# A change to a kernel

A Trainium2 kernel in raw Bass. Each change is traced through the code before it is run; then its result is given, and at the end why.

## The inputs

From the reference program:

~~~python
kernel_name = 'mk_seq_postln_d1_jaxref_r8_9094c1'
~~~

The reference program's inputs, by name, type and shape:

~~~text
L0_attn_x: float32 [2, 512, 512]
L0_attn_in_proj_w: float32 [18560, 512]
L0_attn_conv_w: float32 [10240, 1, 4]
L0_attn_conv_b: float32 [10240]
L0_attn_dt_bias: float32 [128]
L0_attn_A_log: float32 [128]
L0_attn_D: float32 [128]
L0_attn_norm_w: float32 [8192]
L0_attn_out_proj_w: float32 [512, 8192]
L0_ffn_lora_A: float32 [8, 16, 512]
L0_ffn_lora_B: float32 [8, 512, 16]
L0_ffn_W: float32 [512, 512]
L0_ffn_bias: float32 [512]
L0_ffn_lora_weights: float32 [8]
~~~

## The kernel

This version passes the check below. Parts that the changes do not touch are left out, as marked.

~~~python
import concourse.bass as bass
from concourse import mybir
from contextlib import ExitStack
F32 = mybir.dt.float32
F32R = mybir.dt.float32r
ALU = mybir.AluOpType
ACT = mybir.ActivationFunctionType
AX = mybir.AxisListType
P = 128
BATCH, SEQ, HID = 2, 512, 512
TOK = BATCH * SEQ
KC = HID // P
HEADS, HD, NST, GROUPS, TAPS = 128, 64, 128, 8, 4
INTER = HEADS * HD
CHUNKS = TOK // P
CPB = CHUNKS // BATCH
UNITS = 2 * GROUPS
UH = HEADS // UNITS
UT = UH * HD // P
GW = INTER // GROUPS
EPS = 1e-5
TILE_GATE, TILE_HS, TILE_B, TILE_C, TILE_DT = 0, INTER // P, 2 * INTER // P, 2 * INTER // P + GROUPS, 2 * INTER // P + 2 * GROUPS
WORK = [
# ... lines 24 to 29 left out
FIRST = [("DT", 0, (0, 1)), ("B", 0, (0, 1)), ("C", 0, (0, 1))] + [("H", j, (0, 1)) for j in range(UT)] \
# ... lines 31 to 33 left out
        self.kind, self.j, self.batches, self.n, self.item, self.e = kind, j, batches, n, item, e
def _tiles(work, e):
    out, n, item = [], 0, 0
    for step_e, chunk, (kind, j, batches) in work:
# ... lines 38 to 40 left out
_pro, PRE_TILES, PRE_ITEMS = _tiles([(1, 7, w) for w in FIRST], 1)
PROLOGUE = [t for _, _, t in _pro]
_all, GRP_TILES, GRP_ITEMS = _tiles([(e, c, w) for e in range(2) for c in range(8) for w in WORK[e][c]], 0)
STEP_TILES = [[[t for te, tc, t in _all if (te, tc) == (e, c)] for c in range(8)] for e in range(2)]
# ... lines 45 to 56 stand in the diff
def bcast(ap, at, n):
    dims = [list(d) for d in ap.ap]
    return bass.AP(tensor=ap.tensor, offset=ap.offset, ap=dims[:at] + [[0, n]] + dims[at:])
def mixer_ffn_kernel(nc, x_t, x_tok, w_t, unit_chan, group_chan, dt_bias, a_log, wo_t,
                     ffn_w, lora_a, lora_b, lora_w, ffn_bias, eye, upper, out):
    ctx = ExitStack()
    with ctx:
        def sb(name, shape, dt=F32):
            return ctx.enter_context(nc.sbuf_tensor(name, shape, dt))
        def sem(name):
            return ctx.enter_context(nc.semaphore(name))
        def pair(name):
            return [sem(f"{name}{i}") for i in range(2)]
        acum_d = nc.dram_tensor("acum_d", (HEADS, TOK), F32, kind="Internal").ap()
        eacum_d = nc.dram_tensor("eacum_d", (HEADS, TOK), F32, kind="Internal").ap()
        elast_d = nc.dram_tensor("elast_d", (HEADS, CHUNKS), F32, kind="Internal").ap()
        tok_d = nc.dram_tensor("tok_d", (P, UNITS, 3 * CHUNKS * UH), F32, kind="Internal").ap()
        x_hi, x_lo = sb("x_hi", [P, KC, TOK], F32R), sb("x_lo", [P, KC, TOK], F32R)
        hs = sb("hs", [P, 2, UT, TOK])
        gate = sb("gate", [P, BATCH, UT, SEQ])
        bT = sb("bT", [P, TOK])
        c_new = sb("c_new", [P, TOK])
        cT = sb("cT", [P, TOK])
# ... lines 80 to 92 stand in the diff
        g_hi, g_lo = sb("g_hi", [P, 2, UT, P], F32R), sb("g_lo", [P, 2, UT, P], F32R)
        state = sb("state", [P, UH, HD])
        acc = sb("acc", [P, CHUNKS, HID])
        half = sb("half", [P, CHUNKS, HID])
        sqs = sb("sqs", [P, CHUNKS, P])
# ... lines 98 to 112 left out
        d_skip = lambda uslot: uch[:, uslot, UT * (TAPS + 1):UT * (TAPS + 1) + UT]
        norm_w = lambda uslot, j: uch[:, uslot, UT * (TAPS + 2) + j:UT * (TAPS + 2) + j + 1]
        proj = [ctx.enter_context(nc.psum_tensor(f"proj{i}", [P, SEQ], F32)) for i in range(BANKS)]
        p_hid = ctx.enter_context(nc.psum_tensor("p_hid", [P, UH, HD], F32))
        p_yd = ctx.enter_context(nc.psum_tensor("p_yd", [P, UT, P], F32))
        p_st = ctx.enter_context(nc.psum_tensor("p_st", [P, 512], F32))
# ... lines 119 to 125 stand in the diff
        wo_hi_ready, wo_lo_ready = sem("wo_hi_ready"), sem("wo_lo_ready")
        proj_ready = sem("proj_ready")
        proj_free = [sem(f"proj_free{i}") for i in range(BANKS)]
        tap3_done, tap2_done, tap1_done = sem("tap3_done"), sem("tap2_done"), sem("tap1_done")
        hs_ready, b_ready, c_ready = sem("hs_ready"), sem("b_ready"), sem("c_ready")
        hid_ready, xdt_ready, xd_ready = sem("hid_ready"), sem("xdt_ready"), sem("xd_ready")
        cb_ready, cb_taken = sem("cb_ready"), sem("cb_taken")
        seg_ready, clamped, exp_ready, mix_ready = sem("seg_ready"), sem("clamped"), sem("exp_ready"), sem("mix_ready")
        yoff_ready, yoff_scaled = sem("yoff_ready"), sem("yoff_scaled")
        yd_ready, dskip_done, dh_ready, y_ready = sem("yd_ready"), sem("dskip_done"), sem("dh_ready"), sem("y_ready")
# ... lines 136 to 139 left out
        var_ready, var_taken, rs_ready = sem("var_ready"), sem("var_taken"), sem("rs_ready")
# ... lines 141 to 159 left out
        def step(g, e, c):
            return g * 16 + (8 * e + c)
        def carried(g, e, c):
            return g * 12 + (6 * e + 3 * (c // CPB) + c % CPB)
# ... lines 164 to 169 left out
        def tile_n(g, t):
            return t.n if g is None else g * GRP_TILES + (PRE_TILES + t.n)
# ... lines 172 to 178 left out
        def conv_n(g, t, i):
            if g is None:
                return sum(2 for s in PROLOGUE if s.kind in "BCH" and s.n < t.n) + i + 1
            before = sum(2 for s in LOOP_TILES if s.kind in "BCH" and s.n < t.n)
            return g * (2 * (2 * UT + 2)) + (2 * (UT + 2) + before + i + 1)
        def unit_of(g, t):
            if g is None:
                return 0
# ... lines 187 to 203 stand in the diff
        def groups(eng, body):
            body(0, False)
# ... lines 206 to 215 stand in the diff
            return 48 * g + (48 if t.e == 0 else 96)
        def free_w(eng, g, t):
            seq = PROLOGUE if g is None else LOOP_TILES
            k = t.n - 2
            if k >= 0:
                eng.wait_ge(proj_ready, item_n(g, seq[k], len(seq[k].batches) - 1) + 1)
            elif g is not None:
                if isinstance(g, int) and g == 0:
                    p = PROLOGUE[k]
                    eng.wait_ge(proj_ready, item_n(None, p, len(p.batches) - 1) + 1)
# ... lines 226 to 228 left out
        def load_unit(q, u, slot):
            q.dma_start(tok[:, slot].rearrange("p a b c -> p (a b c)"),
                         tok_d[:, bass.ds(u, 1), :].rearrange("p o n -> p (o n)")).then_inc(unit_loaded[slot], 16)
            src = elast_d[bass.ds(u * UH, UH), :].rearrange("a b -> (a b)")
            q.dma_start(elast[:, slot].rearrange("p a b -> p (a b)"),
                         bass.AP(tensor=src.tensor, offset=src.offset, ap=[[0, P], [1, UH * CHUNKS]])).then_inc(unit_loaded[slot], 16)
        def load_channels(q, u, slot):
            q.dma_start(uch[:, slot, :], unit_chan[bass.ds(u, 1)].rearrange("o p n -> p (o n)")).then_inc(unit_loaded[slot], 16)
        def load_group(q, g):
            q.dma_start(gch[:].rearrange("p a b -> p (a b)"),
                         group_chan[bass.ds(g, 1)].rearrange("o p n -> p (o n)")).then_inc(group_loaded, 16)
        def load_decay(q, g, e, c):
            wait(q, yd_ready, step(g, e, c) - 1)
            src = acum_d[bass.ds((2 * g + e) * UH, UH), c * P:(c + 1) * P]
# ... lines 243 to 251 stand in the diff
                             bass.AP(tensor=src.tensor, offset=src.offset,
# ... lines 253 to 288 stand in the diff
                elif t.kind in "BC":
                    at = {"B": TILE_B, "C": TILE_C}[t.kind] + (0 if g is None else g + 1)
                else:
                    at = (TILE_HS if t.kind == "H" else TILE_GATE) + unit_of(g, t) * UT + t.j
                return w_t[bass.ds(at, 1)].rearrange("o p n -> p (o n)")
# ... lines 294 to 307 stand in the diff
            with nc.allow_non_contiguous_dma(reason="one column per chunk, once"):
                sp.dma_start(elast_d.rearrange("h (c o) -> h c o", o=1),
                             sc[3].rearrange("p (c l) -> p c l", c=CHUNKS)[:, :, P - 1:P]).then_inc(acum_stored, 16)
            sp.wait_ge(dve_pre, 31)
            sp.dma_start(tok_d.rearrange("p u n -> p (u n)"),
                         tok_all.rearrange("p u q c h -> p (u q c h)")).then_inc(toks_stored, 16)
            sp.wait_ge(acum_stored, 48)
            sp.wait_ge(toks_stored, 16)
            for slot in range(2):
                sp.wait_ge(unit_loaded[slot], 16)
                load_unit(sp, slot, slot)
            load_decay(sp, 0, 0, 0)
# ... lines 320 to 337 stand in the diff
                             (bias_sb, bass.AP(tensor=ffn_bias.tensor, offset=0, ap=[[0, P], [1, HID]])),
                             (lw[:], lora_w)):
                sp.dma_start(dst, src).then_inc(ffn_loaded, 16)
            for t in range(CHUNKS):
                sp.wait_ge(ln_done, CHUNKS + t + 1)
                sp.dma_start(out[t], acc[:, t, :]).then_inc(stored, 16)
            sp.wait_ge(stored, 16 * CHUNKS)
        @block.tensor
        def _(pe):
            def project(g, t):
                n = tile_n(g, t)
                ws = wslot(g, t)
# ... lines 350 to 360 left out
            def front(g, e, c):
                u = 2 * g + e
                wait(pe, xdt_ready, step(g, e, c))
                if c == 0 or c == CPB:
                    pe.wait_ge(hs_ready, 8 * u + 8)
                for j in range(UT):
                    mm = nc.tensor.transpose(p_hid[:, 2 * j:2 * j + 2, :].rearrange("p a b -> p (a b)"),
                                             hs[:, e, j, c * P:(c + 1) * P], ident[:])
                mm.then_inc(hid_ready, 1)
                if e == 0:
                    if c % CPB == 0:
# ... lines 372 to 385 stand in the diff
                    pe.wait_ge(wo_lo_ready, (2 * g + e + 1) * UT)
                pe.wait_ge(ghi_ready, s + 1)
                pe.wait_ge(glo_ready, s + 1)
                if e == 0:
                    if c == 0:
                        wait(pe, out_summed, 8 * g)
                    else:
                        pe.wait_ge(half_saved, 8 * g + c)
                else:
                    if c == 0:
                        pe.wait_ge(half_saved, 8 * g + 8)
                    else:
                        pe.wait_ge(out_summed, 8 * g + c)
                sl = c % 2
                for j in range(UT):
                    nc.tensor.matmul(p_out[:], g_hi[:, sl, j, :], wo_hi[:, j, :], start=(j == 0), stop=False)
                    nc.tensor.matmul(p_out[:], g_hi[:, sl, j, :], wo_lo[:, j, :], start=False, stop=False)
                    mm = nc.tensor.matmul(p_out[:], g_lo[:, sl, j, :], wo_hi[:, j, :], start=False, stop=(j == UT - 1))
# ... lines 404 to 410 stand in the diff
            pe.wait_ge(x_lo_ready, 1)
            project(None, PROLOGUE[0])
            project(None, PROLOGUE[1])
# ... lines 414 to 429 left out
            def body(g, last):
                for e in range(2):
                    for c in range(8):
# ... lines 433 to 445 left out
                        wait(pe, y_ready, s)
# ... lines 447 to 450 left out
                        if c % CPB != CPB - 1:
                            pe.wait_ge(xd_ready, updates(g, e, c))
                            wait(pe, yoff_scaled, carried(g, e, c))
# ... lines 454 to 469 stand in the diff
                pe.wait_ge(ln_done, t + 1)
                if t >= 2:
# ... lines 472 to 492 left out
                    nc.tensor.matmul(fb[t % 2], yT[:, k, t * P:(t + 1) * P], ffn_w_sb[:, k, :], start=(k == 0), stop=False)
                nc.tensor.matmul(fb[t % 2], midT[:, t * P:(t + 1) * P], lora_b_sb, start=False, stop=True).then_inc(ffn_out, 1)
# ... lines 495 to 506 stand in the diff
                    cols = slice(b * SEQ, (b + 1) * SEQ)
                    if t.kind in ("G0", "G1"):
                        wait(act, gated, 8 * u if t.kind == "G1" else 8 * u - 4)
                        nc.scalar.activation(gate[:, b, t.j, :], src, ACT.Silu).then_inc(proj_free[bank(t, i)], 1)
                        continue
                    if t.kind == "H":
                        wait(act, gated, 8 * u - 8)
                        dst, w, bias = hs[:, us, t.j, cols], conv_w(us, t.j, 3), conv_w(us, t.j, 4)
                        act.wait_ge(unit_loaded[us], chan_count(g, t))
                    else:
                        k = "BC".index(t.kind)
                        if t.kind == "C":
                            wait(act, c_ready, 0 if g is None else 2 * g + 2)
                        dst, w, bias = (bT, c_new)[k][:, cols], gch[:, k, 3:4], gch[:, k, 4:5]
                        act.wait_ge(group_loaded, 16 if g is None else 16 * g + 32)
                    nc.scalar.activation(dst, src, ACT.Identity, scale=w, bias=bias).then_inc(tap3_done, 1)
            def silus(g, tiles):
                for t in tiles:
                    for i, b in enumerate(t.batches):
                        cols = slice(b * SEQ, (b + 1) * SEQ)
                        act.wait_ge(proj_free[bank(t, i)], bank_use(g, t, i))
                        if t.kind == "H":
                            v = hs[:, uslot_of(t), t.j, cols]
                            nc.scalar.activation(v, v, ACT.Silu).then_inc(hs_ready, 1)
                        elif t.kind == "B":
# ... lines 532 to 537 stand in the diff
            act.wait_ge(x_loaded, 16)
            nc.scalar.activation(x_hi[:].rearrange("p a b -> p (a b)"), x_raw.rearrange("p a b -> p (a b)"), ACT.Copy).then_inc(x_hi_ready, 1)
            split_hi(None, PROLOGUE[0])
            split_hi(None, PROLOGUE[1])
# ... lines 542 to 551 left out
            for c in range(CHUNKS):
                ins = nc.scalar.activation(v[:, c, :], a[:, c, :], ACT.Exp, scale=-1.0, bias=a[:, c, P - 1:P])
            ins.then_inc(act_pre, 1)
            nc.scalar.activation(sc[3], sc[2], ACT.Exp).then_inc(act_pre, 1)
# ... lines 556 to 563 stand in the diff
                if t.kind == "H":
# ... lines 565 to 570 stand in the diff
                    for c in range(8):
# ... lines 572 to 586 stand in the diff
                                             ACT.Copy).then_inc(ghi_ready, 1)
                        wait(act, sqs_ready, s)
                        nc.scalar.activation(ysq[:], y[:], ACT.Square).then_inc(sq_ready, 1)
                        o2, e2, c2 = after(ne, ncn)
                        if not (last and off + o2):
                            load_decay(act, g + (off + o2), e2, c2)
                            if c2 % CPB:
                                load_eac(act, g + (off + o2), e2, c2)
                        if c == 7 and not (last and e >= 0 and 2 * (GROUPS - 1) + e + 2 >= UNITS):
                            load_unit(act, 2 * g + (e + 2), e)
                            load_channels(act, 2 * g + (e + 2), e)
                        if e == 0 and c == 4 and not last:
# ... lines 599 to 614 stand in the diff
                            act.wait_ge(out_ready, step(g, 0, pc) + 1)
                            wait(act, out_added, 8 * g - 7 + pc)
                            nc.scalar.activation(half[:, pc, :], p_out[:], ACT.Copy).then_inc(half_saved, 1)
            groups(act, body)
            for t in range(CHUNKS):
                act.wait_ge(tail_T, t + 1)
                nc.scalar.activation(yT[:, :, t * P:(t + 1) * P], proj[t % 2][:].rearrange("p (k l) -> p k l", k=KC),
                                     ACT.Copy).then_inc(tail_copied, 1)
            for b in range(BATCH):
                act.wait_ge(lora_mid, b + 1)
                nc.scalar.activation(midT[:, b * SEQ:(b + 1) * SEQ], proj[b][:], ACT.Copy).then_inc(lora_copied, 1)
# ... lines 626 to 635 stand in the diff
                pool.wait_ge(xdt_ready, step(g, e, c) + 1)
                wait(pool, st_ready, updates(g, e, c) - 1)
                nc.gpsimd.tensor_tensor(xd[:], xdt[:, c % 2], bcast(tok[:, e, 2, c, :], 2, HD), ALU.mult).then_inc(xd_ready, 1)
            def segsum(g, e, c):
                pool.wait_ge(decay_loaded[c % 2], 16 * (8 * g + (4 * e + c // 2 + 1)))
# ... lines 641 to 676 stand in the diff
                            if nxt:
# ... lines 678 to 687 stand in the diff
                            inv_rms(g - 1, 7)
            def gate_y(g, e, c):
                pool.wait_ge(y_ready, step(g, e, c) + 1)
                if c == CPB:
                    for t in [t for t in LOOP_TILES if t.kind == "G1" and t.e == e]:
                        pool.wait_ge(proj_free[bank(t, 0)], bank_use(g, t, 0))
                elif c == 0:
                    tiles = [t for t in LOOP_TILES if t.kind == "G0" and t.e == 1 - e]
                    gg = g if e else g - 1
                    if isinstance(g, int) and g == 0 and e == 0:
                        gg, tiles = None, [t for t in PROLOGUE if t.kind == "G0"]
# ... lines 699 to 713 left out
        def _(dve):
            def tap(g, t, i, shift):
                b = t.batches[i]
                src = proj[bank(t, i)]
                if t.kind == "H":
                    dst, w = hs[:, uslot_of(t), t.j, b * SEQ:(b + 1) * SEQ], conv_w(uslot_of(t), t.j, TAPS - 1 - shift)
                else:
                    x = "BC".index(t.kind)
                    dst, w = (bT, c_new)[x][:, b * SEQ:(b + 1) * SEQ], gch[:, x, TAPS - 1 - shift:TAPS - shift]
                before = {1: tap3_done, 2: tap2_done, 3: tap1_done}[shift]
                done = {1: tap2_done, 2: tap1_done, 3: proj_free[bank(t, i)]}[shift]
                dve.wait_ge(before, conv_n(g, t, i))
                nc.vector.scalar_tensor_tensor(out=dst[:, shift:], in0=src[:, :SEQ - shift], scalar=w,
                                               in1=dst[:, shift:], op0=ALU.mult, op1=ALU.add).then_inc(done, 1)
            def conv(g, t):
                for i in range(len(t.batches)):
                    for shift in (1, 2, 3):
                        tap(g, t, i, shift)
            def clamp(g, e, c):
                dve.wait_ge(seg_ready, step(g, e, c) + 1)
                nc.vector.tensor_scalar(decay[:, c % 2], decay[:, c % 2], 0.0, None, ALU.min).then_inc(clamped, 1)
            def front(g, e, c):
                dve.wait_ge(hid_ready, step(g, e, c) + 1)
                nc.vector.tensor_tensor(xdt[:, c % 2], p_hid[:], bcast(tok[:, e, 1, c, :], 2, HD), ALU.mult).then_inc(xdt_ready, 1)
                if e == 0:
                    dve.wait_ge(cb_ready, 8 * g + c + 1)
                    wait(dve, mix_ready, step(g, 0, c) - 8 + 1)
                    nc.vector.tensor_tensor(cb[:, c, :], p_misc[:, 0:P], tri[:], ALU.mult)
                    nc.vector.tensor_copy(b_tok[:, c, :], p_misc[:, P:2 * P]).then_inc(cb_taken, 1)
                dve.wait_ge(exp_ready, step(g, e, c) + 1)
                dve.wait_ge(cb_taken, 8 * g + (c + 1 if e == 0 else 8))
                nc.vector.tensor_tensor(decay[:, c % 2], decay[:, c % 2], bcast(cb[:, c, :], 1, UH), ALU.mult).then_inc(mix_ready, 1)
            def add_out(g, c):
                dve.wait_ge(out_ready, step(g, 1, c) + 1)
                dve.wait_ge(half_saved, 8 * g + c + 1)
                nc.vector.tensor_tensor(half[:, c, :], half[:, c, :], p_out[:], ALU.add).then_inc(out_summed, 1)
                dve.wait_ge(var_ready, 8 * g + c + 1)
                wait(dve, rs_ready, 8 * g + c)
                nc.vector.tensor_scalar(var[:, c:c + 1], p_misc[:, 2 * P:2 * P + 1], 1.0 / GW, EPS, ALU.mult, ALU.add).then_inc(var_taken, 1)
# ... lines 753 to 767 left out
            for b in range(BATCH):
                dve.wait_ge(proj_ready, b + 1)
                ins = nc.vector.tensor_scalar(sc[0][:, b * SEQ:(b + 1) * SEQ], proj[b][:], small[:, 0:1], None, ALU.add)
# ... lines 771 to 786 left out
            for k in range(7):
                d = 1 << k
                src = sc[1 + k % 2].rearrange("p (c l) -> p c l", c=CHUNKS)
# ... lines 790 to 805 left out
            def body(g, last):
                for e in range(2):
                    for c in range(8):
                        s = step(g, e, c)
                        off, ne, ncn = after(e, c)
                        if c % CPB:
# ... lines 812 to 826 stand in the diff
                        dve.wait_ge(dh_ready, s + 1)
                        wait(dve, ghi_ready, s)
# ... lines 829 to 836 stand in the diff
                            if c % CPB:
                                dve.wait_ge(state_decayed, decays(g, e, c))
                                nc.vector.tensor_tensor(state[:], state[:], pst, ALU.add).then_inc(state_ready, 1)
# ... lines 840 to 860 stand in the diff
                        dve.wait_ge(sq_ready, s + 1)
                        sq_view = ysq[:].rearrange("p a b -> p b a")
                        if e == 0:
                            wait(dve, var_ready, 8 * g - 7 + c)
                            nc.vector.tensor_reduce(sqs[:, c, :], sq_view, AX.X, ALU.add).then_inc(sqs_ready, 1)
                        else:
                            wait(dve, sqs_ready, s)
# ... lines 868 to 875 stand in the diff
                            add_normed(g - 1, 7)
            groups(dve, body)
            add_out(GROUPS - 1, 7)
            add_normed(GROUPS - 1, 7)
            def ln_begin(n, t):
                wait(dve, ln_done, n - 1)
                wait(dve, bn_done, 2 * n)
# ... lines 883 to 913 left out
def kernel(L0_attn_x, L0_attn_in_proj_w, L0_attn_conv_w, L0_attn_conv_b, L0_attn_dt_bias, L0_attn_A_log, L0_attn_D,
# ... lines 915 to 923 left out
    conv = np.concatenate([lay(L0_attn_conv_w).reshape(-1, TAPS), lay(L0_attn_conv_b)[:, None]], axis=1)
# ... lines 925 to 946 left out
    ins = [nc.dram_tensor(k, a.shape, mybir.dt.from_np(a.dtype), kind="ExternalInput").ap() for k, a in arrays.items()]
# ... lines 948 to 951 left out
~~~

## The check

Each version is built for the chip and then run in the instruction-level simulator with its race detector on. The run must end, and the outputs must be finite and agree with the reference within bounds. A version can fail by a data race, a semaphore race, a deadlock, NaN or inf, wrong values, a read of memory that it has not written, or a refusal by the build. The simulator fills memory that was never written with NaN and refuses most reads of bytes that still belong to an earlier tile.

## Change 1, to the kernel above

~~~diff
--- before.py
+++ after.py
@@ -45,12 +45,7 @@
 LOOP_TILES = [t for _, _, t in _all]
 BANKS = 3
 assert PRE_ITEMS % BANKS == 0 and GRP_ITEMS % BANKS == 0 and GRP_TILES % 2 == 0
-GRP_RAWS = GRP_TILES + 2 * UT
-WO_AFTER = [STEP_TILES[e][1][0].n for e in range(2)]
-def raw_of(t):
-    return PRE_TILES + t.n + UT * sum(1 for n in WO_AFTER if n < t.n)
-def raw_of_wo(e, j):
-    return PRE_TILES + WO_AFTER[e] + 1 + UT * e + j
+WO_LOADS = [[STEP_TILES[e][0][0].n, STEP_TILES[e][1][0].n + 2] for e in range(2)]
 def wait(eng, sem, value):
     if not (isinstance(value, int) and value <= 0):
         eng.wait_ge(sem, value)
@@ -80,13 +75,13 @@
         b_tok = sb("b_tok", [P, CHUNKS, NST])
         cb = sb("cb", [P, CHUNKS, P])
         raw = sb("raw", [P, 2, 512])
+        wo_raw = sb("wo_raw", [P, 2, HID])
         w_hi, w_lo = sb("w_hi", [P, 2, KC, P], F32R), sb("w_lo", [P, 2, KC, P], F32R)
         wo_hi, wo_lo = sb("wo_hi", [P, UT, HID], F32R), sb("wo_lo", [P, UT, HID], F32R)
         decay = sb("decay", [P, 2, UH, P])
         eac = sb("eac", [P, 2, UT, P])
         xdt = sb("xdt", [P, 2, UH, HD])
         xd = sb("xd", [P, UH, HD])
-        yoff = sb("yoff", [P, UT, P])
         dh = sb("dh", [P, UT, P])
         y = sb("y", [P, UT, P])
         ysq = sb("ysq", [P, UT, P])
@@ -119,7 +114,7 @@
         p_out = ctx.enter_context(nc.psum_tensor("p_out", [P, HID], F32))
         p_misc = ctx.enter_context(nc.psum_tensor("p_misc", [P, 512], F32))
         x_loaded, cst_loaded, acc_loaded = sem("x_loaded"), sem("cst_loaded"), sem("acc_loaded")
-        raw_loaded, decay_loaded, eac_loaded = pair("raw_loaded"), pair("decay_loaded"), pair("eac_loaded")
+        raw_loaded, wo_loaded, decay_loaded, eac_loaded = pair("raw_loaded"), pair("wo_loaded"), pair("decay_loaded"), pair("eac_loaded")
         unit_loaded, group_loaded = pair("unit_loaded"), sem("group_loaded")
         x_hi_ready, x_lo_ready = sem("x_hi_ready"), sem("x_lo_ready")
         w_hi_ready, w_lo_ready = sem("w_hi_ready"), sem("w_lo_ready")
@@ -187,17 +182,14 @@
             return 2 * g + (t.e if t.kind == "G1" else t.e + 1)
         def uslot_of(t):
             return t.e if t.kind == "G1" else 1 - t.e
-        def raw_n(g, t):
-            return t.n if g is None else g * GRP_RAWS + raw_of(t)
-        def raw_slot(g, t):
-            return (t.n if g is None else raw_of(t)) % 2
         def wslot(g, t):
             return (t.n if g is None else PRE_TILES + t.n) % 2
         def tiles_of(e, c, last):
             return [t for t in STEP_TILES[e][c] if not (last and e == 1 and t.kind != "G1")]
         def split_after(e, c, i, last):
-            n = STEP_TILES[e][c][i].n + 1
-            off, t = (1, LOOP_TILES[0]) if n == len(LOOP_TILES) else (0, LOOP_TILES[n])
+            n = STEP_TILES[e][c][i].n + 2
+            off, t = divmod(n, GRP_TILES)
+            t = LOOP_TILES[t]
             if last and (off or (t.e == 1 and t.kind != "G1")):
                 return None
             return off, t
@@ -206,10 +198,10 @@
             with eng.Fori(1, GROUPS - 1) as g:
                 body(g, False)
             body(GROUPS - 1, True)
-        def raw_n0(g, t):
-            return t.n if g is None else raw_of(t)
-        def raw_round(g, n):
-            return n // 2 + 1 if g is None else g * (GRP_RAWS // 2) + (n // 2 + 1)
+        def raw_round(g, t):
+            return t.n // 2 + 1 if g is None else g * (GRP_TILES // 2) + ((PRE_TILES + t.n) // 2 + 1)
+        def wo_round(g, e, j):
+            return g * UT + (e * UT // 2 + j // 2 + 1)
         def chan_count(g, t):
             if g is None:
                 return 16
@@ -243,9 +235,8 @@
             q.dma_start(decay[:, c % 2], bass.AP(tensor=src.tensor, offset=src.offset,
                                                   ap=[[0, P], [TOK, UH], [1, P]])).then_inc(decay_loaded[c % 2], 16)
         def load_eac(q, g, e, c):
-            n = carried(g, e, c)
             slot = (carried(0, e, c) - 1) % 2
-            wait(q, yoff_scaled, n - 2)
+            wait(q, dh_ready, step(g, e, c) - 1)
             for h2 in range(2):
                 src = eacum_d[bass.ds((2 * g + e) * UH + h2, 1), c * P:(c + 1) * P]
                 q.dma_start(eac[h2 * HD:(h2 + 1) * HD, slot],
@@ -253,36 +244,19 @@
                                      ap=[[0, HD], [2 * TOK, UT], [1, P]])).then_inc(eac_loaded[slot], 16)
         @block.sync
         def _(sp):
-            def load_raw(n, slot, src, free):
-                for s, v in free:
-                    wait(sp, s, v)
-                sp.dma_start(raw[:, slot, :], src).then_inc(raw_loaded[slot], 16)
-            def raw_use(g, k):
-                seq = RAWS if g is not None else [("T", t, None) for t in PROLOGUE]
-                k2 = k - 2
-                if g is None:
-                    if k2 < 0:
-                        return []
-                    gg, what = None, seq[k2]
-                elif k2 >= 0:
-                    gg, what = g, seq[k2]
-                else:
-                    if isinstance(g, int) and g == 0:
-                        gg, what = None, ("T", PROLOGUE[k2], None)
-                    else:
-                        gg, what = g - 1, seq[k2]
-                if what[0] == "T":
-                    n = tile_n(gg, what[1]) + 1
-                    return [(w_hi_ready, n), (w_lo_ready, n)]
-                n = (2 * gg + what[1]) * UT + what[2] + 1
-                return [(wo_hi_ready, n), (wo_lo_ready, n)]
-            RAWS = []
-            for t in LOOP_TILES:
-                RAWS.append(("T", t, None))
-                if t.n in WO_AFTER:
-                    RAWS += [("W", t.e, j) for j in range(UT)]
-            assert all(raw_of(w[1]) - PRE_TILES == k for k, w in enumerate(RAWS) if w[0] == "T")
-            assert all(raw_of_wo(w[1], w[2]) - PRE_TILES == k for k, w in enumerate(RAWS) if w[0] == "W")
+            def load_w(g, t):
+                n = tile_n(g, t) - 1
+                if g is None and t.n < 2:
+                    n = 0
+                wait(sp, w_hi_ready, n)
+                wait(sp, w_lo_ready, n)
+                sp.dma_start(raw[:, wslot(g, t), :], w_src(g, t)).then_inc(raw_loaded[wslot(g, t)], 16)
+            def load_wo(g, e, j):
+                n = (2 * g + e) * UT + (j - 1)
+                wait(sp, wo_hi_ready, n)
+                wait(sp, wo_lo_ready, n)
+                sp.dma_start(wo_raw[:, j % 2, :], wo_t[bass.ds((2 * g + e) * UT + j, 1)].rearrange("o p n -> p (o n)")
+                             ).then_inc(wo_loaded[j % 2], 16)
             def w_src(g, t):
                 if t.kind == "DT":
                     at = TILE_DT
@@ -294,14 +268,14 @@
             sp.dma_start(x_raw, x_t).then_inc(x_loaded, 16)
             for dst, src in ((small[:, 0:1], dt_bias), (small[:, 1:2], a_log), (ident[:], eye), (tri[:], upper)):
                 sp.dma_start(dst, src).then_inc(cst_loaded, 16)
-            for k, t in enumerate(PROLOGUE[:2]):
-                load_raw(k, k % 2, w_src(None, t), [])
+            for t in PROLOGUE[:2]:
+                load_w(None, t)
             load_channels(sp, 0, 0)
             load_channels(sp, 1, 1)
             load_group(sp, 0)
             sp.dma_start(acc[:], x_tok).then_inc(acc_loaded, 16)
-            for k, t in enumerate(PROLOGUE[2:], 2):
-                load_raw(k, k % 2, w_src(None, t), raw_use(None, k))
+            for t in PROLOGUE[2:]:
+                load_w(None, t)
             sp.wait_ge(act_pre, 5)
             sp.dma_start(acum_d, sc[2]).then_inc(acum_stored, 16)
             sp.dma_start(eacum_d, sc[3]).then_inc(acum_stored, 16)
@@ -320,18 +294,14 @@
             load_decay(sp, 0, 0, 1)
             load_eac(sp, 0, 0, 1)
             def body(g, last):
-                k = 0
                 for e in range(2):
                     for c in range(8):
                         for t in STEP_TILES[e][c]:
                             if t in tiles_of(e, c, last):
-                                load_raw(k, (PRE_TILES + k) % 2, w_src(g, t), raw_use(g, k))
-                            k += 1
-                            if t.n in WO_AFTER:
-                                for j in range(UT):
-                                    at = (2 * g + e) * UT + j
-                                    load_raw(k, (PRE_TILES + k) % 2, wo_t[bass.ds(at, 1)].rearrange("o p n -> p (o n)"), raw_use(g, k))
-                                    k += 1
+                                load_w(g, t)
+                            if t.n in WO_LOADS[e]:
+                                for j in range(UT // 2):
+                                    load_wo(g, e, UT // 2 * WO_LOADS[e].index(t.n) + j)
             groups(sp, body)
             sp.wait_ge(gated, step(GROUPS - 1, 1, 0))
             for dst, src in ((ffn_w_sb, ffn_w), (lora_a_sb, lora_a), (lora_b_sb, lora_b),
@@ -372,14 +342,11 @@
                         pe.wait_ge(b_ready, 2 * g + 2)
                         pe.wait_ge(c_ready, 2 * g + 2)
                     wait(pe, cb_taken, 8 * g + c)
-                    if c == 0:
-                        wait(pe, var_taken, 8 * g - 1)
-                    else:
-                        wait(pe, var_taken, 8 * g)
+                    wait(pe, var_taken, 8 * g - 2 + min(c, 2))
                     cols = slice(c * P, (c + 1) * P)
                     nc.tensor.matmul(p_misc[:, 0:P], bT[:, cols], cT[:, cols], start=True, stop=True)
                     nc.tensor.transpose(p_misc[:, P:2 * P], bT[:, cols], ident[:]).then_inc(cb_ready, 1)
-            def project_out(g, e, c, at_end=False):
+            def project_out(g, e, c, last=False):
                 s = step(g, e, c)
                 if c == 0:
                     pe.wait_ge(wo_hi_ready, (2 * g + e + 1) * UT)
@@ -404,7 +371,7 @@
                 mm.then_inc(out_ready, 1)
                 if e == 1:
                     pe.wait_ge(sqs_ready, s + 1)
-                    pe.wait_ge(cb_taken, 8 * g + (8 if c < 7 or at_end else 9))
+                    pe.wait_ge(cb_taken, 8 * g + (8 if c < 6 or last else c + 3))
                     wait(pe, var_taken, 8 * g + c)
                     nc.tensor.matmul(p_misc[:, 2 * P:2 * P + 1], sqs[:, c, :], ones[:], start=True, stop=True).then_inc(var_ready, 1)
             pe.wait_ge(x_hi_ready, 1)
@@ -454,16 +421,16 @@
                             nc.tensor.matmul(p_st[:], b_tok[:, c, :], xd[:].rearrange("p a b -> p (a b)"),
                                              start=True, stop=True).then_inc(st_ready, 1)
                         off, ne, ncn = after(e, c)
+                        if not (last and off):
+                            front(g + off, ne, ncn)
                         if c:
-                            project_out(g, e, c - 1)
+                            project_out(g, e, c - 1, last)
                         elif e:
                             project_out(g, 0, 7)
                         elif not (isinstance(g, int) and g == 0):
                             project_out(g - 1, 1, 7)
                         for t in todo:
                             project(g, t)
-                        if not (last and off):
-                            front(g + off, ne, ncn)
             groups(pe, body)
             project_out(GROUPS - 1, 1, 7, True)
             for t in range(CHUNKS):
@@ -495,12 +462,14 @@
         @block.scalar
         def _(act):
             def split_hi(g, t):
-                s = raw_slot(g, t)
-                act.wait_ge(raw_loaded[s], 16 * raw_round(g, raw_n0(g, t)))
+                s = wslot(g, t)
+                act.wait_ge(raw_loaded[s], 16 * raw_round(g, t))
                 free_w(act, g, t)
-                nc.scalar.activation(w_hi[:, wslot(g, t)].rearrange("p a b -> p (a b)"), raw[:, s, :], ACT.Copy).then_inc(w_hi_ready, 1)
-            def drain_proj(g, t):
+                nc.scalar.activation(w_hi[:, s].rearrange("p a b -> p (a b)"), raw[:, s, :], ACT.Copy).then_inc(w_hi_ready, 1)
+            def drain_proj(g, t, items=(0, 1)):
                 for i, b in enumerate(t.batches):
+                    if i not in items:
+                        continue
                     act.wait_ge(proj_ready, item_n(g, t, i) + 1)
                     src = proj[bank(t, i)][:]
                     u, us = unit_of(g, t), uslot_of(t)
@@ -532,6 +501,10 @@
                             nc.scalar.activation(bT[:, cols], bT[:, cols], ACT.Silu).then_inc(b_ready, 1)
                         else:
                             nc.scalar.activation(cT[:, cols], c_new[:, cols], ACT.Silu).then_inc(c_ready, 1)
+            def lookahead(g, e, c, i, last):
+                nxt = split_after(e, c, i, last)
+                if nxt:
+                    split_hi(g + nxt[0], nxt[1])
             def exps(g, e, c):
                 act.wait_ge(clamped, step(g, e, c) + 1)
                 nc.scalar.activation(decay[:, c % 2], decay[:, c % 2], ACT.Exp).then_inc(exp_ready, 1)
@@ -556,8 +529,9 @@
             drain_proj(None, PROLOGUE[1])
             split_hi(None, PROLOGUE[2])
             for k, t in enumerate(PROLOGUE[2:], 2):
-                if k + 1 < len(PROLOGUE):
-                    split_hi(None, PROLOGUE[k + 1])
+                nxt = PROLOGUE[k + 1] if k + 1 < len(PROLOGUE) else None
+                if nxt:
+                    split_hi(None, nxt)
                 if t.kind == "G0" and t.j == 0:
                     act.wait_ge(toks_stored, 16)
                 drain_proj(None, t)
@@ -565,6 +539,7 @@
                     silus(None, [PROLOGUE[k - 1]] if t.j else [PROLOGUE[1], PROLOGUE[2]])
             silus(None, [t for t in PROLOGUE if t.kind == "H" and t.j == UT - 1])
             split_hi(0, LOOP_TILES[0])
+            split_hi(0, LOOP_TILES[1])
             exps(0, 0, 0)
             def body(g, last):
                 for e in range(2):
@@ -572,15 +547,18 @@
                         s = step(g, e, c)
                         off, ne, ncn = after(e, c)
                         tiles = tiles_of(e, c, last)
-                        for i, t in enumerate(tiles):
-                            nxt = split_after(e, c, i, last)
-                            if nxt:
-                                split_hi(g + nxt[0], nxt[1])
-                            drain_proj(g, t)
-                            if i == 0 and not (last and off):
-                                exps(g + off, ne, ncn)
-                        if not tiles and not (last and off):
+                        if tiles:
+                            drain_proj(g, tiles[0], (0,))
+                        if e == 1 and c == 7 and not last:
+                            act.wait_ge(yoff_ready, carried(g, 1, 7))
+                            silus(g, [t for t in LOOP_TILES if t.kind == "C"])
+                        if tiles and len(tiles[0].batches) == 1:
+                            lookahead(g, e, c, 0, last)
+                        if not (last and off):
                             exps(g + off, ne, ncn)
+                        if tiles and len(tiles[0].batches) == 2:
+                            lookahead(g, e, c, 0, last)
+                            drain_proj(g, tiles[0], (1,))
                         act.wait_ge(gated, s + 1)
                         wait(act, out_ready, s - 1)
                         nc.scalar.activation(g_hi[:, c % 2].rearrange("p a b -> p (a b)"), y[:].rearrange("p a b -> p (a b)"),
@@ -599,16 +577,15 @@
                             act.wait_ge(tap1_done, conv_n(None, PROLOGUE[2], 1) if isinstance(g, int) and g == 0
                                         else conv_n(g - 1, [t for t in LOOP_TILES if t.kind == "C"][0], 1))
                             load_group(act, g + 1)
+                        for i, t in enumerate(tiles[1:], 1):
+                            lookahead(g, e, c, i, last)
+                            drain_proj(g, t)
                         silus(g, [t for t in tiles if t.kind in "BH"])
-                        if e == 1 and c == 7 and not last:
-                            act.wait_ge(yoff_ready, carried(g, 1, 7))
-                            silus(g, [t for t in LOOP_TILES if t.kind == "C"])
                         if c == 0:
                             for j in range(UT):
-                                r = raw_of_wo(e, j)
-                                act.wait_ge(raw_loaded[r % 2], 16 * raw_round(g, r))
+                                act.wait_ge(wo_loaded[j % 2], 16 * wo_round(g, e, j))
                                 wait(act, out_ready, step(g, e, 0))
-                                nc.scalar.activation(wo_hi[:, j, :], raw[:, r % 2, :], ACT.Identity,
+                                nc.scalar.activation(wo_hi[:, j, :], wo_raw[:, j % 2, :], ACT.Identity,
                                                      scale=norm_w(e, j)).then_inc(wo_hi_ready, 1)
                         if (e == 0 and c > 0) or (e == 1 and c == 0):
                             pc = c - 1 if e == 0 else 7
@@ -626,10 +603,10 @@
         @block.gpsimd
         def _(pool):
             def split_lo(g, t):
-                s, ws = raw_slot(g, t), wslot(g, t)
+                s = wslot(g, t)
                 pool.wait_ge(w_hi_ready, tile_n(g, t) + 1)
-                nc.gpsimd.tensor_tensor(w_lo[:, ws].rearrange("p a b -> p (a b)"), raw[:, s, :],
-                                        w_hi[:, ws].rearrange("p a b -> p (a b)").bitcast(F32), ALU.subtract).then_inc(w_lo_ready, 1)
+                nc.gpsimd.tensor_tensor(w_lo[:, s].rearrange("p a b -> p (a b)"), raw[:, s, :],
+                                        w_hi[:, s].rearrange("p a b -> p (a b)").bitcast(F32), ALU.subtract).then_inc(w_lo_ready, 1)
             def decay_hidden(g, e, c):
                 if c % CPB == CPB - 1:
                     return
@@ -641,36 +618,36 @@
                 if c == 0:
                     pool.wait_ge(unit_loaded[e], 48 * g + 48)
                 nc.gpsimd.tensor_tensor(decay[:, c % 2], decay[:, c % 2], bcast(tok[:, e, 0, c, :], 2, P), ALU.add).then_inc(seg_ready, 1)
+            def skip(g, e, c):
+                if c == 0:
+                    pool.wait_ge(hs_ready, 8 * (2 * g + e) + 8)
+                nc.gpsimd.tensor_tensor(dh[:], hs[:, e, :, c * P:(c + 1) * P], bcast(d_skip(e), 2, P), ALU.mult
+                                        ).then_inc(dskip_done if c % CPB else dh_ready, 1)
             nc.gpsimd.memset(ones[:], 1.0)
             nc.gpsimd.memset(minus_half[:], -0.5).then_inc(pool_pre, 1)
             pool.wait_ge(pool_pre, 1)
             for t in PROLOGUE:
                 split_lo(None, t)
             split_lo(0, LOOP_TILES[0])
+            split_lo(0, LOOP_TILES[1])
             segsum(0, 0, 0)
+            skip(0, 0, 0)
             decay_hidden(0, 0, 0)
             def body(g, last):
                 for e in range(2):
                     for c in range(8):
                         s = step(g, e, c)
                         off, ne, ncn = after(e, c)
-                        if not (last and off):
-                            segsum(g + off, ne, ncn)
-                        wait(pool, y_ready, s)
-                        if c == 0:
-                            pool.wait_ge(hs_ready, 8 * (2 * g + e) + 8)
-                        ins = nc.gpsimd.tensor_tensor(dh[:], hs[:, e, :, c * P:(c + 1) * P], bcast(d_skip(e), 2, P), ALU.mult)
                         if c % CPB:
-                            ins.then_inc(dskip_done, 1)
                             pool.wait_ge(dskip_done, carried(g, e, c))
                             pool.wait_ge(yoff_scaled, carried(g, e, c))
-                            nc.gpsimd.tensor_tensor(dh[:], dh[:], yoff[:], ALU.add).then_inc(dh_ready, 1)
-                        else:
-                            ins.then_inc(dh_ready, 1)
+                            nc.gpsimd.tensor_tensor(dh[:], dh[:], eac[:, (carried(0, e, c) - 1) % 2], ALU.add).then_inc(dh_ready, 1)
                         if c % CPB in (1, 2):
                             pool.wait_ge(yoff_ready, carried(g, e, c))
                             pool.wait_ge(state_ready, updates(g, e, c) - 1)
                             nc.gpsimd.tensor_tensor(state[:], state[:], bcast(elast[:, e, :, c], 2, HD), ALU.mult).then_inc(state_decayed, 1)
+                        if not (last and off):
+                            segsum(g + off, ne, ncn)
                         tiles = tiles_of(e, c, last)
                         for i, t in enumerate(tiles):
                             nxt = split_after(e, c, i, last)
@@ -678,10 +655,14 @@
                                 split_lo(g + nxt[0], nxt[1])
                             if i == 0:
                                 gate_y(g, e, c)
+                                if not (last and off):
+                                    skip(g + off, ne, ncn)
+                                    decay_hidden(g + off, ne, ncn)
                         if not tiles:
                             gate_y(g, e, c)
-                        if not (last and off):
-                            decay_hidden(g + off, ne, ncn)
+                            if not (last and off):
+                                skip(g + off, ne, ncn)
+                                decay_hidden(g + off, ne, ncn)
                         if e == 1 and c > 0:
                             inv_rms(g, c - 1)
                         elif e == 0 and c == 0 and not (isinstance(g, int) and g == 0):
@@ -812,15 +793,11 @@
                             dve.wait_ge(yoff_ready, carried(g, e, c))
                             slot = (carried(0, e, c) - 1) % 2
                             dve.wait_ge(eac_loaded[slot], 32 * (6 * g + ((carried(0, e, c) - 1) // 2 + 1)))
-                            dve.wait_ge(dh_ready, s)
-                            nc.vector.tensor_tensor(yoff[:], p_st[:].rearrange("p (a b) -> p a b", a=UT), eac[:, slot],
+                            nc.vector.tensor_tensor(eac[:, slot], p_st[:].rearrange("p (a b) -> p a b", a=UT), eac[:, slot],
                                                     ALU.mult).then_inc(yoff_scaled, 1)
                         tiles = [t for t in tiles_of(e, c, last) if t.kind in "BCH"]
                         if tiles:
                             tap(g, tiles[0], 0, 1)
-                        if not (last and off):
-                            clamp(g + off, ne, ncn)
-                        if tiles:
                             tap(g, tiles[0], 0, 2)
                             tap(g, tiles[0], 0, 3)
                         dve.wait_ge(yd_ready, s + 1)
@@ -829,8 +806,6 @@
                         wait(dve, sq_ready, s)
                         wait(dve, glo_ready, s)
                         nc.vector.tensor_tensor(y[:], p_yd[:], dh[:], ALU.add).then_inc(y_ready, 1)
-                        if tiles:
-                            tap(g, tiles[0], 1, 1)
                         if c % CPB != CPB - 1:
                             dve.wait_ge(st_ready, updates(g, e, c))
                             pst = p_st[:].rearrange("p (a b) -> p a b", a=UH)
@@ -840,21 +815,15 @@
                             else:
                                 nc.vector.tensor_copy(state[:], pst).then_inc(state_ready, 1)
                         if tiles:
+                            tap(g, tiles[0], 1, 1)
+                        if not (last and off):
+                            clamp(g + off, ne, ncn)
+                        if tiles:
                             tap(g, tiles[0], 1, 2)
-                        if e == 1 and c > 0:
-                            add_out(g, c - 1)
-                        elif e == 0 and c == 0 and not (isinstance(g, int) and g == 0):
-                            add_out(g - 1, 7)
+                        if not (last and off):
+                            front(g + off, ne, ncn)
                         if tiles:
                             tap(g, tiles[0], 1, 3)
-                        for t in tiles[1:]:
-                            conv(g, t)
-                        if c == 0:
-                            for j in range(UT):
-                                r = raw_of_wo(e, j)
-                                dve.wait_ge(wo_hi_ready, (2 * g + e) * UT + (j + 1))
-                                nc.vector.scalar_tensor_tensor(out=wo_lo[:, j, :], in0=raw[:, r % 2, :], scalar=norm_w(e, j),
-                                                               in1=wo_hi[:, j, :].bitcast(F32), op0=ALU.mult, op1=ALU.subtract).then_inc(wo_lo_ready, 1)
                         dve.wait_ge(ghi_ready, s + 1)
                         nc.vector.tensor_tensor(g_lo[:, c % 2].rearrange("p a b -> p (a b)"), y[:].rearrange("p a b -> p (a b)"),
                                                 g_hi[:, c % 2].rearrange("p a b -> p (a b)").bitcast(F32), ALU.subtract).then_inc(glo_ready, 1)
@@ -868,8 +837,17 @@
                             nc.vector.tensor_reduce(sqt[:], sq_view, AX.X, ALU.add).then_inc(sqt_ready, 1)
                             dve.wait_ge(sqt_ready, 8 * g + c + 1)
                             nc.vector.tensor_tensor(sqs[:, c, :], sqs[:, c, :], sqt[:], ALU.add).then_inc(sqs_ready, 1)
-                        if not (last and off):
-                            front(g + off, ne, ncn)
+                        for t in tiles[1:]:
+                            conv(g, t)
+                        if e == 1 and c > 0:
+                            add_out(g, c - 1)
+                        elif e == 0 and c == 0 and not (isinstance(g, int) and g == 0):
+                            add_out(g - 1, 7)
+                        if c == 0:
+                            for j in range(UT):
+                                dve.wait_ge(wo_hi_ready, (2 * g + e) * UT + (j + 1))
+                                nc.vector.scalar_tensor_tensor(out=wo_lo[:, j, :], in0=wo_raw[:, j % 2, :], scalar=norm_w(e, j),
+                                                               in1=wo_hi[:, j, :].bitcast(F32), op0=ALU.mult, op1=ALU.subtract).then_inc(wo_lo_ready, 1)
                         if e == 1 and c > 0:
                             add_normed(g, c - 1)
                         elif e == 0 and c == 0 and not (isinstance(g, int) and g == 0):
~~~

### Trace

1. The diff in order.
   - Constants: `raw_of`, `GRP_RAWS` and `WO_AFTER` go; `WO_LOADS` comes.
   - Buffers: `wo_raw` [P,2,HID] and the `wo_loaded` pair are new; `yoff` is removed.
   - `split_after` looks two tiles ahead; `raw_round` is rewritten and `wo_round` is new.
   - `load_eac` waits on `dh_ready` instead of `yoff_scaled`.
   - SP: `load_w` and `load_wo` replace `load_raw`.
   - PE: `front` moves ahead of `project_out`; the `var_taken` and `cb_taken` counts on `p_misc` change.
   - ACT: `drain_proj` takes `items`; the step becomes item 0, C silus, `exps`, item 1, and later the remaining tiles.
   - Pool: `skip` is computed a step early; the `dh` add reads `eac`.
   - DVE: the product goes into `eac` in place; `clamp`, `front`, the taps, `add_out` and `wo_lo` change order.

2. Space. `wo_raw` adds 2·512·4 = 4096 bytes per partition. `yoff` frees 4·128·4 = 2048, since UT = 8·64/128 = 4. Growth is 2 KiB, and the full total cannot be formed because some allocations are left out.

3. `wo_raw` slots. Is a slot overwritten early? `load_wo` waits for `(2 * g + e) * UT + (j - 1)` on both `wo_hi_ready` and `wo_lo_ready`. For unit 0, j=2 the count is 1, so j=0 has been split. For unit 1, j=0 the count is 3, so j=2 of unit 0 is done. Each slot receives two loads per unit. `wo_round` gives 1, 1, 2, 2 for (0,0,j), 3 for (0,1,0) and 5 for (1,0,0). The counts agree.

4. The second half of `wo` is loaded at tile F+2, where F is the first tile of chunk 1. ACT needs it at the end of chunk 0. Does SP get there? `load_w(F+2)` waits for the splits through F, and the lookahead of two has split through F+1 by the end of chunk 0. This closes by `n = STEP_TILES[e][c][i].n + 2`, with the two extra splits before the loop covering tiles 0 and 1.

5. `eac` in place. A load for c=3 reuses the slot of c=1. Its wait `dh_ready, step(g, e, c) - 1` covers steps through s-2, which is c=1, and Pool's add is what increments `dh_ready`. For c=5 the previous user is c=2, which is earlier still. Pool reads only after `yoff_scaled`. No overlap remains, and the dropped DVE wait on `dh_ready` guarded only `yoff`.

6. `dh`. `skip(next)` runs after `gate_y`, which waits `y_ready, step + 1`, so DVE's read of the old `dh` is finished. `d_skip` is loaded before `skip`, because `segsum` at c=0 waits `unit_loaded[e], 48 * g + 48` earlier on the same queue. The add waits on `dskip_done` itself.

7. `p_misc`. At (g,1,7) PE runs `front(g+1,0,0)`, needing `var_taken` 8g+6, supplied by `add_out(g,5)` in DVE's chunk 6. Then `project_out(g,1,6)` needs `cb_taken` 8g+9, from the DVE `front` of that step. The next `front` needs 8g+7, from `add_out(g,6)`, which follows that DVE `front`. For c=7 the count is 8g+10. In the last group the plain 8g+8 is used. PE writes and DVE reads of this bank stay ordered.

8. ACT against DVE within one step. Which drain feeds each tap? In `drain_proj`, a B, C or H tile ends in `...bias=bias).then_inc(tap3_done, 1)`, once per item. DVE's `tap` with shift 1 starts with `dve.wait_ge(before, conv_n(g, t, i))`, where `before` is `tap3_done`.

9. The numbers in the loop for g=0: the prologue has UT+2 = 6 conv tiles, hence 12 increments. For the first loop conv tile `conv_n` returns 12+0+0+1 = 13 for item 0 and 14 for item 1. The 14th increment exists only after ACT drains item 1 of that tile.

10. ACT's new order in the step is `drain_proj(g, tiles[0], (0,))`, then `exps(g + off, ne, ncn)`, then, for a two-batch tile, `lookahead` and `drain_proj(g, tiles[0], (1,))`. If the conv tile is instead among `tiles[1:]`, both its items are drained later still. In either place item 1 comes after `exps`.

11. What does `exps` wait for? `act.wait_ge(clamped, step(g, e, c) + 1)` for the following step. With the current step s that is s+2. Only `clamp` increments `clamped`, and the clamp for step s+1 is the one issued in DVE's step s.

12. DVE's new order after `y_ready` and the state update is `tap(g, tiles[0], 1, 1)`, then `clamp(g + off, ne, ncn)`, then `tap(g, tiles[0], 1, 2)`. Before the change `clamp` stood after `tap(g, tiles[0], 0, 1)`, which needs only item 0, and ACT drained both items before `exps`.

13. Put together for the first step with a conv tile: DVE stands at `tap(…,1,1)` waiting for `tap3_done` ≥ 14. ACT has supplied 13 at most and stands in `exps` waiting for `clamped` ≥ s+2. The clamp that would supply it is behind the blocked tap.

14. Can another path release either wait? `tap3_done` has one incrementing line, on ACT. `clamped` has one, on DVE. The Trainium skill's Tensor engine page gives both the ScalarE and VectorE queues as strict FIFO, so neither `clamp` nor the drain can overtake the blocked instruction.

15. Does such a step surely occur? The contents of `WORK` are left out. However, `conv_n` counts `2 * (2 * UT + 2)` = 20 conv items per group, or ten two-item tiles, and DVE itself indexes `t.batches[1]` of its first B, C or H tile. `exps` is skipped only at the final step of the last group. So group 0 meets the cycle on every schedule.

16. Among the remaining moves are the early C silus at (1,7), and PE `front` ahead of the remaining projections. Both depend on where `WORK` places the C and H tiles, and on left-out PE lines, so nothing is decided there. They would come no earlier than the cycle above.

17. Weighing: slot counts, `eac`, `dh` and `p_misc` close by their waits. The two-engine cycle of steps 8 to 14 is certain and stops group 0. The forecast is a hang, with ACT in `exps` and DVE in `tap(…,1,1)`, before any output is stored.

Verdict before the run: it deadlocks (chance of passing: 3 in 100).

### Result

The version deadlocked.

~~~text
DeadlockException: Deadlock detected!
simulate(): machine quiescent with 13 timeline(s) still parked — deadlock:
  Core 0: DVE waits for ACT, ACT waits for DVE.
  The program has branches, so an instruction said to be still to come may never run.
  Core 0: DVE is stuck at I-7661 (TensorScalarPtr, kernel.py:707): tap3_done (Sem124) is 13 and must be >= 14. ACT I-4669 (Activation, kernel.py:491) would add 1, but comes 4 instructions after I-4663, where ACT is stuck; 46 more instructions would add to it.
  Core 0: ACT is stuck at I-4663 (Activation, kernel.py:510): clamped (Sem136) is 1 and must be >= 2. DVE I-7663 (TensorScalarPtr, kernel.py:715) would add 1, but comes 1 instruction after I-7661, where DVE is stuck; 46 m
~~~

## Trying a fix

Step 13 found it: DVE holds at `tap(g, tiles[0], 1, 1)` with `tap3_done` 13 of 14, ACT holds in `exps` with `clamped` 1 of 2. A repair can put `clamp` before that tap; moving it keeps ACT's new order.

~~~diff
--- before.py
+++ after.py
@@ -815,9 +815,8 @@
                             else:
                                 nc.vector.tensor_copy(state[:], pst).then_inc(state_ready, 1)
-                        if tiles:
-                            tap(g, tiles[0], 1, 1)
                         if not (last and off):
                             clamp(g + off, ne, ncn)
                         if tiles:
+                            tap(g, tiles[0], 1, 1)
                             tap(g, tiles[0], 1, 2)
                         if not (last and off):
~~~

`clamp` now waits only for `seg_ready`, which Pool's `segsum` supplies without either item-1 event, so `exps` and then the second drain can run. No count or buffer changes. The remaining risk is PE: `project_out` at the group boundary waits for a `cb_taken` of DVE's later `front`, which is safe only if left-out lines project the first tile earlier. Those lines likely do so, and a pass is more likely than not. Chance of passing: 77 in 100.

The patched version passed the check.

The pass confirms that the cycle between `exps` and `tap(g, tiles[0], 1, 1)` was the fault, and shows no second one in the simulator; the patched version was not run on a chip. Moving `clamp` one tap earlier cures the cycle and adds no wait. ACT's split drain and the other moves stay. No run tested those hunks alone, and the forecast's early projection on PE was a guess at left-out lines.

## Why change 1 failed

The deciding rule is program order per engine: the code gives the order, and the Trainium skill's Tensor engine page calls the ScalarE and VectorE queues strict FIFO. Before the change, ACT drained both items ahead of `exps`, and `clamp` stood right after `tap(g, tiles[0], 0, 1)`, which needs only item 0. A chip would therefore hang as well (not run).

The trace in hindsight. The forecast was right. Steps 9 to 13 decided it, and they hold: the count on `tap3_done`, the wait of `exps` for the next step's clamp, and that clamp queued behind the tap. Step 15 argued round the left-out `WORK`; the message shows the cycle already in the first step. Step 16 rested on left-out lines, and its "no earlier" for the PE move was a guess. The pass of the patched version, which keeps those moves and the hunks of steps 3 to 7, settles them for the simulator only.

To carry over. When a change splits one engine's work around a wait, or reorders the engine that satisfies that wait, list both queues side by side and check that nothing ahead of the releasing instruction needs, directly or through another engine, work queued behind the wait.
